# Split-float32r one-hot lookups for nine tables, a 26×26 pair product, and a re-interleaved schedule with reassigned PSUM banks

A Trainium2 kernel in raw Bass, reviewed for correctness before it was run.

## The reference

~~~python
import numpy as np
import jax
import jax.numpy as jnp
def _softmax(x, axis=-1):
    return jax.nn.softmax(x, axis=axis)
def _gelu(x):
    return jax.nn.gelu(x, approximate=True)
def _silu(x):
    return jax.nn.silu(x)
def _sigmoid(x):
    return jax.nn.sigmoid(x)
def _layernorm(x, axis=-1, eps=1e-05):
    m = jnp.mean(x, axis=axis, keepdims=True)
    v = jnp.var(x, axis=axis, keepdims=True)
    return (x - m) / jnp.sqrt(v + eps)
def _scatter_add(tgt, idx, src, axis=0):
    return tgt.at[idx].add(src)
def _segment_sum(src, seg, n):
    return jax.ops.segment_sum(src, seg, n)
kernel_name = 'mk_dlrm_tower_d1_rec_r8_b4df61'
def setup_inputs(seed: int=0):
    np.random.seed(seed)
    _w = jnp.asarray
    def _rec_inputs():
        import jax
        import jax.numpy as jnp
        _tk = jax.random.key(seed)
        ids = jnp.stack([jax.random.randint(jax.random.fold_in(_tk, 200 + f), (512,), 0, v, jnp.int32) for f, v in enumerate([1000, 125000, 1250, 1250, 12500, 1250, 12500, 12500, 12500, 1250, 1250, 1250, 1000, 1000, 12500, 1250, 12500, 12500, 1250, 1250, 12500, 1250, 1000, 1250, 1250, 1250])], axis=1)
        tbl_0 = 0.05 * jax.random.normal(jax.random.fold_in(_tk, 500 + 0), (1000, 128), jnp.float32)
        tbl_1 = 0.05 * jax.random.normal(jax.random.fold_in(_tk, 500 + 1), (125000, 128), jnp.float32)
        tbl_2 = 0.05 * jax.random.normal(jax.random.fold_in(_tk, 500 + 2), (1250, 128), jnp.float32)
        tbl_3 = 0.05 * jax.random.normal(jax.random.fold_in(_tk, 500 + 3), (1250, 128), jnp.float32)
        tbl_4 = 0.05 * jax.random.normal(jax.random.fold_in(_tk, 500 + 4), (12500, 128), jnp.float32)
        tbl_5 = 0.05 * jax.random.normal(jax.random.fold_in(_tk, 500 + 5), (1250, 128), jnp.float32)
        tbl_6 = 0.05 * jax.random.normal(jax.random.fold_in(_tk, 500 + 6), (12500, 128), jnp.float32)
        tbl_7 = 0.05 * jax.random.normal(jax.random.fold_in(_tk, 500 + 7), (12500, 128), jnp.float32)
        tbl_8 = 0.05 * jax.random.normal(jax.random.fold_in(_tk, 500 + 8), (12500, 128), jnp.float32)
        tbl_9 = 0.05 * jax.random.normal(jax.random.fold_in(_tk, 500 + 9), (1250, 128), jnp.float32)
        tbl_10 = 0.05 * jax.random.normal(jax.random.fold_in(_tk, 500 + 10), (1250, 128), jnp.float32)
        tbl_11 = 0.05 * jax.random.normal(jax.random.fold_in(_tk, 500 + 11), (1250, 128), jnp.float32)
        tbl_12 = 0.05 * jax.random.normal(jax.random.fold_in(_tk, 500 + 12), (1000, 128), jnp.float32)
        tbl_13 = 0.05 * jax.random.normal(jax.random.fold_in(_tk, 500 + 13), (1000, 128), jnp.float32)
        tbl_14 = 0.05 * jax.random.normal(jax.random.fold_in(_tk, 500 + 14), (12500, 128), jnp.float32)
        tbl_15 = 0.05 * jax.random.normal(jax.random.fold_in(_tk, 500 + 15), (1250, 128), jnp.float32)
        tbl_16 = 0.05 * jax.random.normal(jax.random.fold_in(_tk, 500 + 16), (12500, 128), jnp.float32)
        tbl_17 = 0.05 * jax.random.normal(jax.random.fold_in(_tk, 500 + 17), (12500, 128), jnp.float32)
        tbl_18 = 0.05 * jax.random.normal(jax.random.fold_in(_tk, 500 + 18), (1250, 128), jnp.float32)
        tbl_19 = 0.05 * jax.random.normal(jax.random.fold_in(_tk, 500 + 19), (1250, 128), jnp.float32)
        tbl_20 = 0.05 * jax.random.normal(jax.random.fold_in(_tk, 500 + 20), (12500, 128), jnp.float32)
        tbl_21 = 0.05 * jax.random.normal(jax.random.fold_in(_tk, 500 + 21), (1250, 128), jnp.float32)
        tbl_22 = 0.05 * jax.random.normal(jax.random.fold_in(_tk, 500 + 22), (1000, 128), jnp.float32)
        tbl_23 = 0.05 * jax.random.normal(jax.random.fold_in(_tk, 500 + 23), (1250, 128), jnp.float32)
        tbl_24 = 0.05 * jax.random.normal(jax.random.fold_in(_tk, 500 + 24), (1250, 128), jnp.float32)
        tbl_25 = 0.05 * jax.random.normal(jax.random.fold_in(_tk, 500 + 25), (1250, 128), jnp.float32)
        _rk = jax.random.fold_in(_tk, 7)
        r_dense_features = -0.000520686 + 1.00062 * jax.random.normal(jax.random.fold_in(_rk, 101), (512, 128), jnp.float32)
        W_top1 = 0.0405887 * jax.random.normal(jax.random.fold_in(_tk, 801), (607, 512), jnp.float32)
        W_top2 = 0.0441942 * jax.random.normal(jax.random.fold_in(_tk, 802), (512, 256), jnp.float32)
        W_top3 = 0.0625 * jax.random.normal(jax.random.fold_in(_tk, 803), (256, 1), jnp.float32)
        b_top1 = jnp.zeros((512,), jnp.float32)
        b_top2 = jnp.zeros((256,), jnp.float32)
        return (r_dense_features, ids, tbl_0, tbl_1, tbl_2, tbl_3, tbl_4, tbl_5, tbl_6, tbl_7, tbl_8, tbl_9, tbl_10, tbl_11, tbl_12, tbl_13, tbl_14, tbl_15, tbl_16, tbl_17, tbl_18, tbl_19, tbl_20, tbl_21, tbl_22, tbl_23, tbl_24, tbl_25, W_top1, b_top1, W_top2, b_top2, W_top3)
    r_dense_features, ids, tbl_0, tbl_1, tbl_2, tbl_3, tbl_4, tbl_5, tbl_6, tbl_7, tbl_8, tbl_9, tbl_10, tbl_11, tbl_12, tbl_13, tbl_14, tbl_15, tbl_16, tbl_17, tbl_18, tbl_19, tbl_20, tbl_21, tbl_22, tbl_23, tbl_24, tbl_25, W_top1, b_top1, W_top2, b_top2, W_top3 = _rec_inputs()
    def _L0_rec_setup():
        import jax, jax.numpy as jnp
        import numpy as np
        B, F, D = (2048, 26, 128)
        key = jax.random.key(seed)
        k1, k2 = jax.random.split(key)
        dense_features = jax.random.normal(k1, (B, D), dtype=jnp.float32)
        sparse_values = jax.random.normal(k2, (B, F, D), dtype=jnp.float32)
        return {'dense_features': dense_features, 'sparse_values': sparse_values}
    _L0_rec_all = _L0_rec_setup()
    _L0_rec_in = {k: v for k, v in _L0_rec_all.items() if k in ()}
    del _L0_rec_all
    return {'r_dense_features': r_dense_features, 'ids': ids, 'tbl_0': tbl_0, 'tbl_1': tbl_1, 'tbl_2': tbl_2, 'tbl_3': tbl_3, 'tbl_4': tbl_4, 'tbl_5': tbl_5, 'tbl_6': tbl_6, 'tbl_7': tbl_7, 'tbl_8': tbl_8, 'tbl_9': tbl_9, 'tbl_10': tbl_10, 'tbl_11': tbl_11, 'tbl_12': tbl_12, 'tbl_13': tbl_13, 'tbl_14': tbl_14, 'tbl_15': tbl_15, 'tbl_16': tbl_16, 'tbl_17': tbl_17, 'tbl_18': tbl_18, 'tbl_19': tbl_19, 'tbl_20': tbl_20, 'tbl_21': tbl_21, 'tbl_22': tbl_22, 'tbl_23': tbl_23, 'tbl_24': tbl_24, 'tbl_25': tbl_25, 'W_top1': W_top1, 'b_top1': b_top1, 'W_top2': W_top2, 'b_top2': b_top2, 'W_top3': W_top3}
def reference(r_dense_features, ids, tbl_0, tbl_1, tbl_2, tbl_3, tbl_4, tbl_5, tbl_6, tbl_7, tbl_8, tbl_9, tbl_10, tbl_11, tbl_12, tbl_13, tbl_14, tbl_15, tbl_16, tbl_17, tbl_18, tbl_19, tbl_20, tbl_21, tbl_22, tbl_23, tbl_24, tbl_25, W_top1, b_top1, W_top2, b_top2, W_top3):
    import jax
    import jax.numpy as jnp
    def _L0_rec_ref(dense_features, sparse_values):
        import jax, jax.numpy as jnp
        import numpy as np
        B, F, D = (2048, 26, 128)
        sd = jnp.einsum('bfd,bd->bf', sparse_values, dense_features)
        ss = jnp.einsum('bfd,bgd->bfg', sparse_values, sparse_values)
        iu, ju = jnp.triu_indices(F, k=1)
        pairs = ss[:, iu, ju]
        return jnp.concatenate([dense_features, sd, pairs], axis=1)
    e = jnp.stack([tbl_0[ids[:, 0]], tbl_1[ids[:, 1]], tbl_2[ids[:, 2]], tbl_3[ids[:, 3]], tbl_4[ids[:, 4]], tbl_5[ids[:, 5]], tbl_6[ids[:, 6]], tbl_7[ids[:, 7]], tbl_8[ids[:, 8]], tbl_9[ids[:, 9]], tbl_10[ids[:, 10]], tbl_11[ids[:, 11]], tbl_12[ids[:, 12]], tbl_13[ids[:, 13]], tbl_14[ids[:, 14]], tbl_15[ids[:, 15]], tbl_16[ids[:, 16]], tbl_17[ids[:, 17]], tbl_18[ids[:, 18]], tbl_19[ids[:, 19]], tbl_20[ids[:, 20]], tbl_21[ids[:, 21]], tbl_22[ids[:, 22]], tbl_23[ids[:, 23]], tbl_24[ids[:, 24]], tbl_25[ids[:, 25]]], axis=1)
    z = _L0_rec_ref(r_dense_features, e)
    z = z.reshape(z.shape[0], -1)
    h = jnp.concatenate([z, r_dense_features], axis=1)
    h = jnp.maximum(h @ W_top1 + b_top1, 0.0)
    h = jnp.maximum(h @ W_top2 + b_top2, 0.0)
    y = h @ W_top3
    return y
_drawn_inputs = setup_inputs
def setup_inputs(seed=0):
    import zlib
    import numpy as np
    out = dict(_drawn_inputs(seed))
    spreads = {'b_top1': (0.0, 0.1), 'b_top2': (0.0, 0.1)}
    factors = {}
    for name, (base, spread) in spreads.items():
        noise = np.random.default_rng([zlib.crc32(name.encode()), seed]).standard_normal(out[name].shape)
        drawn = base * np.exp(spread * noise) if base else spread * noise
        out[name] = jnp.asarray(drawn.astype(out[name].dtype))
    for name, factor in factors.items():
        out[name] = (out[name] * factor).astype(out[name].dtype)
    return out
~~~

## The kernel before

This version passed the check below.

~~~python
import concourse.bass as bass
from concourse import mybir
from contextlib import ExitStack
def dlrm_tower(nc, dense_t, ids, ids_t, tables, w1, b1_t, w2, b2_t, w3_t, out):
    fp32 = mybir.dt.float32
    i32 = mybir.dt.int32
    ALU = mybir.AluOpType
    ACT = mybir.ActivationFunctionType
    P = 128
    D, B = dense_t.shape
    F = len(tables)
    N = F + 1
    SLOT = 32
    TILES = B // P
    H1, H2 = w2.shape
    H1B, H2B = H1 // P, H2 // P
    PAIRS = N * (N - 1) // 2
    KC = 3
    KP = PAIRS // KC
    PAIR0 = [g * (N - 1) - g * (g - 1) // 2 for g in range(N)]
    HALF = SLOT // 2
    BY_PRODUCT = [f for f in (0, 12, 13, 22, 23, 24) if tables[f].shape[0] <= 10 * P]
    GATHERED = [f for f in range(F) if f not in BY_PRODUCT]
    GROUP = 4
    GROUPS = [GATHERED[i:i + GROUP] for i in range(0, len(GATHERED), GROUP)]
    NG = len(GROUPS)
    def full(f):
        return tables[f].shape[0] // P
    def chunks(f):
        rows = tables[f].shape[0]
        return [P] * full(f) + ([rows % P] if rows % P else [])
    MAXC = max(len(chunks(f)) for f in BY_PRODUCT)
    SIZES = sorted({tables[f].shape[0] for f in BY_PRODUCT})
    TBUF = 3
    OBUF = 8
    JBUF = 3
    JOBS = []
    flips = [(t, g) for t in range(TILES) for g in range(NG)]
    for n in range(len(BY_PRODUCT)):
        JOBS.append(("product", n, None))
        for _ in range(2):
            JOBS.append(("flip", *flips.pop(0)))
    for t in range(TILES):
        while flips and flips[0][0] <= t:
            JOBS.append(("flip", *flips.pop(0)))
        for stage in ("gram", "turn", "layer1", "layer2", "layer3"):
            JOBS.append((stage, t, None))
    COLUMN_JOBS = [j for j in JOBS if j[0] in ("product", "flip")]
    def column_jobs_for(t):
        return 1 + max(n for n, j in enumerate(COLUMN_JOBS) if j[0] == "product" or j[1] <= t)
    def runs(group):
        found = []
        for i, f in enumerate(group):
            if found and found[-1][1] + found[-1][2] == f:
                found[-1][2] += 1
            else:
                found.append([i, f, 1])
        return found
    with ExitStack() as ctx:
        def sb(name, shape, dt=fp32):
            return ctx.enter_context(nc.sbuf_tensor(name, shape, dt))
        def ps(name, shape):
            return ctx.enter_context(nc.psum_tensor(name, shape, fp32))
        def sem(name):
            return ctx.enter_context(nc.semaphore(name))
        index = sb("index", [P, TILES, F], i32)
        id_row = sb("id_row", [P, len(BY_PRODUCT), B], i32)
        row_of = {s: sb(f"row_of_{s}", [P, MAXC]) for s in SIZES}
        table = sb("table", [P, TBUF, MAXC, D])
        onehot = sb("onehot", [P, OBUF, B])
        rows = sb("rows", [P, TILES, len(GATHERED), D])
        et = sb("et", [P, B, SLOT])
        dense = sb("dense", [P, B])
        ident = sb("ident", [P, P])
        w1d = sb("w1d", [P, 2, H1])
        w1s = sb("w1s", [P, H1])
        w1p = sb("w1p", [KP, KC, H1])
        w2s = sb("w2s", [P, H1B, H2])
        w3s = sb("w3s", [P, H2B])
        b1s = sb("b1s", [P, H1B])
        b2s = sb("b2s", [P, H2B])
        gram_t = sb("gram_t", [P, F, SLOT])
        pairs = sb("pairs", [P, PAIRS])
        pairs_t = sb("pairs_t", [KP, KC, P])
        h1 = sb("h1", [P, H1B, P])
        h2 = sb("h2", [P, H2B, P])
        y = sb("y", [1, B])
        job_ps = ps("job_ps", [P, JBUF, 512])
        gram_ps = ps("gram_ps", [P, 2, 512])
        z_ps = ps("z_ps", [P, 512])
        h1_ps = ps("h1_ps", [P, 2, 512])
        index_loaded = sem("index_loaded")
        id_row_loaded = [sem(f"id_row_loaded_{n}") for n in range(len(BY_PRODUCT))]
        table_loaded = [sem(f"table_loaded_{n}") for n in range(len(BY_PRODUCT))]
        dense_loaded = sem("dense_loaded")
        w1d_loaded = sem("w1d_loaded")
        w1p_loaded = sem("w1p_loaded")
        w2_loaded = sem("w2_loaded")
        small_loaded = sem("small_loaded")
        gathered = [[sem(f"gathered_{t}_{g}") for g in range(NG)] for t in range(TILES)]
        ident_zeroed = sem("ident_zeroed")
        ident_ready = sem("ident_ready")
        row_of_ready = sem("row_of_ready")
        pad_zeroed = sem("pad_zeroed")
        dense_placed = sem("dense_placed")
        w1_summed = sem("w1_summed")
        onehot_ready = sem("onehot_ready")
        onehot_used = sem("onehot_used")
        flip_done = sem("flip_done")
        job_drained = sem("job_drained")
        gram_done = sem("gram_done")
        gram_turned = sem("gram_turned")
        pairs_packed = sem("pairs_packed")
        pairs_turned = sem("pairs_turned")
        pairs_t_ready = sem("pairs_t_ready")
        h1_done = sem("h1_done")
        h1_ready = sem("h1_ready")
        h2_done = sem("h2_done")
        h2_ready = sem("h2_ready")
        y_done = sem("y_done")
        y_ready = sem("y_ready")
        stored = sem("stored")
        def chunks_before(n):
            return sum(len(chunks(f)) for f in BY_PRODUCT[:n])
        block = ctx.enter_context(nc.Block())
        @block.sync
        def _(sp):
            sp.dma_start(index[:], ids.rearrange("(t p) f -> p t f", p=P)).then_inc(index_loaded, 16)
            for n, f in enumerate(BY_PRODUCT):
                sp.dma_start(id_row[:, n, :], ids_t[f:f + 1, :].to_broadcast([P, B])).then_inc(id_row_loaded[n], 16)
                if n >= TBUF:
                    sp.wait_ge(onehot_used, chunks_before(n - TBUF + 1))
                c, rest = full(f), tables[f].shape[0] % P
                sp.dma_start(table[:, n % TBUF, 0:c, :],
                             tables[f][0:c * P, :].rearrange("(p c) d -> p c d", c=c)).then_inc(table_loaded[n], 16)
                if rest:
                    sp.dma_start(table[0:rest, n % TBUF, c, :], tables[f][c * P:c * P + rest, :])\
                      .then_inc(table_loaded[n], 16)
            sp.wait_ge(y_ready, TILES)
            sp.dma_start(out.rearrange("b a -> a b"), y[:]).then_inc(stored, 16)
            sp.wait_ge(stored, 16)
        @block.gpsimd
        def _(pool):
            nc.gpsimd.memset(ident[:], 0.0).then_inc(ident_zeroed, 1)
            for s in SIZES:
                c = s // P
                nc.gpsimd.iota(row_of[s][:, 0:c], [[1, c]], base=0, channel_multiplier=c,
                               allow_small_or_imprecise_dtypes=True).then_inc(row_of_ready, 1)
                nc.gpsimd.iota(row_of[s][:, c:c + 1], [[0, 1]], base=c * P, channel_multiplier=1,
                               allow_small_or_imprecise_dtypes=True).then_inc(row_of_ready, 1)
            pool.wait_ge(ident_zeroed, 1)
            nc.gpsimd.affine_select(out=ident[:], in_=ident[:], compare_op=ALU.not_equal, fill=1.0, base=0,
                                    pattern=[[-1, P]], channel_multiplier=1).then_inc(ident_ready, 1)
            pool.wait_ge(index_loaded, 16)
            for t in range(TILES):
                for g, group in enumerate(GROUPS):
                    for i, f in enumerate(group):
                        nc.gpsimd.indirect_dma_start(
                            rows[:, t, g * GROUP + i, :], None, tables[f],
                            bass.IndirectOffsetOnAxis(index[:, t, f:f + 1], 0)).then_inc(gathered[t][g], 16)
        @block.vector
        def _(dve):
            nc.vector.memset(et[:, :, N:SLOT], 0.0).then_inc(pad_zeroed, 1)
            dve.wait_ge(row_of_ready, 2 * len(SIZES))
            done = [0]
            def make_onehots(n, f):
                dve.wait_ge(id_row_loaded[n], 16)
                for c, k in enumerate(chunks(f)):
                    if done[0] >= OBUF:
                        dve.wait_ge(onehot_used, done[0] - OBUF + 1)
                    nc.vector.tensor_scalar(onehot[0:k, done[0] % OBUF, :], id_row[0:k, n, :],
                                            row_of[tables[f].shape[0]][0:k, c:c + 1], None,
                                            ALU.is_equal).then_inc(onehot_ready, 1)
                    done[0] += 1
            def pack_pairs(t):
                dve.wait_ge(gram_done, t + 1)
                if t:
                    dve.wait_ge(pairs_packed, F * t)
                nc.vector.transpose(
                    gram_t[:].rearrange("p g (k i) -> p g k i", k=2),
                    gram_ps[:, :, 0:HALF * N].rearrange("p k (i g) -> p g k i", g=N)[:, 0:F])\
                    .then_inc(gram_turned, 1)
                dve.wait_ge(gram_turned, t + 1)
                if t:
                    dve.wait_ge(pairs_turned, t)
                for g in range(F):
                    nc.vector.tensor_copy(pairs[:, PAIR0[g]:PAIR0[g] + F - g],
                                          gram_t[:, g, g + 1:N]).then_inc(pairs_packed, 1)
            for kind, a, b in JOBS:
                if kind == "product":
                    make_onehots(a, BY_PRODUCT[a])
                    if a == 0:
                        dve.wait_ge(w1d_loaded, 32)
                        nc.vector.tensor_tensor(w1s[:], w1d[:, 0, :], w1d[:, 1, :], ALU.add).then_inc(w1_summed, 1)
                elif kind == "gram":
                    pack_pairs(a)
        @block.scalar
        def _(act):
            act.dma_start(dense[:], dense_t).then_inc(dense_loaded, 16)
            act.dma_start(w1d[:, 0, :], w1[0:P, :]).then_inc(w1d_loaded, 16)
            act.dma_start(w1d[:, 1, :], w1[P + PAIRS:, :]).then_inc(w1d_loaded, 16)
            act.dma_start(w1p[:], w1[P:P + PAIRS, :].rearrange("(c p) n -> p c n", p=KP)).then_inc(w1p_loaded, 16)
            act.dma_start(w2s[:], w2.rearrange("(c p) n -> p c n", p=P)).then_inc(w2_loaded, 16)
            act.dma_start(b1s[:], b1_t).then_inc(small_loaded, 16)
            act.dma_start(b2s[:], b2_t).then_inc(small_loaded, 16)
            act.dma_start(w3s[:], w3_t).then_inc(small_loaded, 16)
            act.wait_ge(dense_loaded, 16)
            nc.scalar.activation(et[:, :, 0], dense[:], ACT.Copy).then_inc(dense_placed, 1)
            drained = 0
            for kind, a, b in JOBS:
                if kind == "product":
                    act.wait_ge(onehot_used, chunks_before(a + 1))
                    nc.scalar.activation(et[:, :, BY_PRODUCT[a] + 1], job_ps[:, drained % JBUF, :],
                                         ACT.Copy).then_inc(job_drained, 1)
                    drained += 1
                elif kind == "flip":
                    act.wait_ge(flip_done, NG * a + b + 1)
                    found = runs(GROUPS[b])
                    for i, f, k in found:
                        copy = nc.scalar.activation(
                            et[:, a * P:(a + 1) * P, f + 1:f + 1 + k].rearrange("p b f -> p f b"),
                            job_ps[:, drained % JBUF, i * P:(i + k) * P].rearrange("p (f b) -> p f b", b=P),
                            ACT.Copy)
                    copy.then_inc(job_drained, 1)
                    drained += 1
                elif kind == "turn":
                    act.wait_ge(pairs_turned, a + 1)
                    if a:
                        act.wait_ge(h1_done, 2 * a)
                    nc.scalar.activation(pairs_t[:].rearrange("p c b -> p (c b)"), z_ps[0:KP, 0:KC * P],
                                         ACT.Copy).then_inc(pairs_t_ready, 1)
                elif kind == "layer1":
                    if a == 0:
                        act.wait_ge(small_loaded, 48)
                    else:
                        act.wait_ge(h2_done, a)
                    for m in range(H1B):
                        act.wait_ge(h1_done, 2 * a + m // 2 + 1)
                        nc.scalar.activation(h1[:, m, :], h1_ps[:, m // 2, (m % 2) * P:(m % 2 + 1) * P],
                                             ACT.Relu, bias=b1s[:, m:m + 1]).then_inc(h1_ready, 1)
                elif kind == "layer2":
                    act.wait_ge(h2_done, a + 1)
                    if a:
                        act.wait_ge(y_done, a)
                    for m in range(H2B):
                        nc.scalar.activation(h2[:, m, :], z_ps[:, m * P:(m + 1) * P], ACT.Relu,
                                             bias=b2s[:, m:m + 1]).then_inc(h2_ready, 1)
                elif kind == "layer3":
                    act.wait_ge(y_done, a + 1)
                    nc.scalar.activation(y[:, a * P:(a + 1) * P], h1_ps[0:1, 0, 0:P], ACT.Copy)\
                      .then_inc(y_ready, 1)
        @block.tensor
        def _(pe):
            pe.wait_ge(ident_ready, 1)
            jobs = 0
            for kind, a, b in JOBS:
                if kind in ("product", "flip"):
                    bank = jobs % JBUF
                    if jobs >= JBUF:
                        pe.wait_ge(job_drained, jobs - JBUF + 1)
                    jobs += 1
                if kind == "product":
                    rest = tables[BY_PRODUCT[a]].shape[0] % P
                    pe.wait_ge(table_loaded[a], 32 if rest else 16)
                    sizes = chunks(BY_PRODUCT[a])
                    for c, k in enumerate(sizes):
                        used = chunks_before(a) + c
                        pe.wait_ge(onehot_ready, used + 1)
                        nc.tensor.matmul(job_ps[:, bank, :], table[0:k, a % TBUF, c, :],
                                         onehot[0:k, used % OBUF, :], start=c == 0,
                                         stop=c == len(sizes) - 1).then_inc(onehot_used, 1)
                elif kind == "flip":
                    pe.wait_ge(gathered[a][b], 16 * len(GROUPS[b]))
                    for i in range(len(GROUPS[b])):
                        flip = nc.tensor.transpose(job_ps[:, bank, i * P:(i + 1) * P],
                                                   rows[:, a, b * GROUP + i, :], ident[:])
                    flip.then_inc(flip_done, 1)
                elif kind == "gram":
                    pe.wait_ge(job_drained, column_jobs_for(a))
                    if a == 0:
                        pe.wait_ge(dense_placed, 1)
                        pe.wait_ge(pad_zeroed, 1)
                    else:
                        pe.wait_ge(gram_turned, a)
                    for q in range(P // SLOT):
                        for i in range(SLOT):
                            e = et[:, a * P + q * SLOT + i, :]
                            o = (i % HALF) * N
                            gram = nc.tensor.matmul(gram_ps[q * SLOT:(q + 1) * SLOT, i // HALF, o:o + N],
                                                    e, e[:, 0:N], start=True, stop=True)
                    gram.then_inc(gram_done, 1)
                elif kind == "turn":
                    if a:
                        pe.wait_ge(h2_ready, H2B * a)
                    for c in range(KC):
                        pe.wait_ge(pairs_packed, F * a + sum(PAIR0[g] < (c + 1) * KP for g in range(F)))
                        turn = nc.tensor.transpose(z_ps[0:KP, c * P:(c + 1) * P],
                                                   pairs[:, c * KP:(c + 1) * KP], ident[:])
                    turn.then_inc(pairs_turned, 1)
                elif kind == "layer1":
                    if a == 0:
                        pe.wait_ge(w1_summed, 1)
                        pe.wait_ge(dense_loaded, 16)
                        pe.wait_ge(w1p_loaded, 16)
                    else:
                        pe.wait_ge(y_ready, a)
                    for m in range(H1B):
                        o = h1_ps[:, m // 2, (m % 2) * P:(m % 2 + 1) * P]
                        nc.tensor.matmul(o, w1s[:, m * P:(m + 1) * P], dense[:, a * P:(a + 1) * P],
                                         start=True, stop=False)
                        if m == 0:
                            pe.wait_ge(pairs_t_ready, a + 1)
                        for c in range(KC):
                            layer = nc.tensor.matmul(o, w1p[:, c, m * P:(m + 1) * P], pairs_t[:, c, :],
                                                     start=False, stop=c == KC - 1)
                        if m % 2:
                            layer.then_inc(h1_done, 1)
                elif kind == "layer2":
                    if a == 0:
                        pe.wait_ge(w2_loaded, 16)
                    for m in range(H2B):
                        for c in range(H1B):
                            if m == 0:
                                pe.wait_ge(h1_ready, H1B * a + c + 1)
                            layer = nc.tensor.matmul(z_ps[:, m * P:(m + 1) * P], w2s[:, c, m * P:(m + 1) * P],
                                                     h1[:, c, :], start=c == 0, stop=c == H1B - 1)
                    layer.then_inc(h2_done, 1)
                else:
                    pe.wait_ge(h2_ready, H2B * (a + 1))
                    if a == 0:
                        pe.wait_ge(small_loaded, 48)
                    for c in range(H2B):
                        layer = nc.tensor.matmul(h1_ps[0:1, 0, 0:P], w3s[:, c:c + 1], h2[:, c, :],
                                                 start=c == 0, stop=c == H2B - 1)
                    layer.then_inc(y_done, 1)
def kernel(**inputs):
    import numpy as np
    import concourse.bacc as bacc
    from concourse.bass_utils import run_bass_kernel_spmd
    def columns(v):
        return v.reshape(-1, 128).T
    given = {
        "dense_t": np.asarray(inputs["r_dense_features"]).T,
        "ids": np.asarray(inputs["ids"]),
        "ids_t": np.asarray(inputs["ids"]).T,
        **{f"tbl_{f}": np.asarray(inputs[f"tbl_{f}"]) for f in range(26)},
        "w1": np.asarray(inputs["W_top1"]),
        "b1_t": columns(np.asarray(inputs["b_top1"])),
        "w2": np.asarray(inputs["W_top2"]),
        "b2_t": columns(np.asarray(inputs["b_top2"])),
        "w3_t": columns(np.asarray(inputs["W_top3"])),
    }
    nc = bacc.Bacc("TRN2", target_bir_lowering=False, num_devices=1)
    arrays, aps = {}, {}
    for name, array in given.items():
        arrays[name] = np.ascontiguousarray(array)
        aps[name] = nc.dram_tensor(name, arrays[name].shape, mybir.dt.from_np(arrays[name].dtype),
                                   kind="ExternalInput").ap()
    out = nc.dram_tensor("out", (512, 1), mybir.dt.float32, kind="ExternalOutput").ap()
    dlrm_tower(nc, aps["dense_t"], aps["ids"], aps["ids_t"], [aps[f"tbl_{f}"] for f in range(26)],
               aps["w1"], aps["b1_t"], aps["w2"], aps["b2_t"], aps["w3_t"], out)
    return run_bass_kernel_spmd(nc, [arrays], core_ids=[0]).results[0]["out"]
~~~

## The change

Nine small tables are now looked up by one-hot product. Each table is split into a rounded high part (ScalarE) and a residual low part (VectorE), so two fast float32r matmuls per chunk recover nearly full fp32 precision. The pair product drops to 26 stationary and 26 moving columns, which allows a tighter `et` slot. Its PSUM is double-buffered and it is issued in blocks of 32 samples, so the next tile's products are issued around the current tile's turn, ahead of its layer 1. Layer 1's activation is shared between ScalarE and VectorE through two separate banks, `h_ps` and `z_ps`.

~~~diff
--- before.py
+++ after.py
@@ -2,25 +2,27 @@
 from concourse import mybir
 from contextlib import ExitStack
 def dlrm_tower(nc, dense_t, ids, ids_t, tables, w1, b1_t, w2, b2_t, w3_t, out):
     fp32 = mybir.dt.float32
+    fp32r = mybir.dt.float32r
     i32 = mybir.dt.int32
     ALU = mybir.AluOpType
     ACT = mybir.ActivationFunctionType
     P = 128
     D, B = dense_t.shape
     F = len(tables)
     N = F + 1
-    SLOT = 32
+    BLOCK = 32
+    SLOT = 28
     TILES = B // P
     H1, H2 = w2.shape
     H1B, H2B = H1 // P, H2 // P
     PAIRS = N * (N - 1) // 2
     KC = 3
     KP = PAIRS // KC
     PAIR0 = [g * (N - 1) - g * (g - 1) // 2 for g in range(N)]
-    HALF = SLOT // 2
-    BY_PRODUCT = [f for f in (0, 12, 13, 22, 23, 24) if tables[f].shape[0] <= 10 * P]
+    HALF = BLOCK // 2
+    BY_PRODUCT = [f for f in (0, 12, 13, 22, 23, 24, 25, 11, 10) if tables[f].shape[0] <= 10 * P]
     GATHERED = [f for f in range(F) if f not in BY_PRODUCT]
     GROUP = 4
     GROUPS = [GATHERED[i:i + GROUP] for i in range(0, len(GATHERED), GROUP)]
     NG = len(GROUPS)
@@ -30,22 +32,40 @@
         rows = tables[f].shape[0]
         return [P] * full(f) + ([rows % P] if rows % P else [])
     MAXC = max(len(chunks(f)) for f in BY_PRODUCT)
     SIZES = sorted({tables[f].shape[0] for f in BY_PRODUCT})
-    TBUF = 3
+    TBUF = 2
+    IBUF = 4
     OBUF = 8
-    JBUF = 3
+    JBUF = 2
+    GBUF = 2
     JOBS = []
-    flips = [(t, g) for t in range(TILES) for g in range(NG)]
+    flips = [("flip", t, g) for t in range(TILES) for g in range(NG)]
     for n in range(len(BY_PRODUCT)):
         JOBS.append(("product", n, None))
-        for _ in range(2):
-            JOBS.append(("flip", *flips.pop(0)))
+        if n > 0:
+            JOBS += [flips.pop(0)]
+            if n % 4 == 3:
+                JOBS += [flips.pop(0)]
+    while flips[0][1] == 0:
+        JOBS.append(flips.pop(0))
+    GQ = BLOCK
+    grams = [[("gram", t, q) for q in range(P // GQ)] for t in range(TILES)]
+    JOBS += grams[0]
     for t in range(TILES):
-        while flips and flips[0][0] <= t:
-            JOBS.append(("flip", *flips.pop(0)))
-        for stage in ("gram", "turn", "layer1", "layer2", "layer3"):
-            JOBS.append((stage, t, None))
+        flip = [flips.pop(0) for _ in range(len(flips)) if flips[0][1] == t + 1]
+        JOBS += flip
+        if t + 1 < TILES:
+            JOBS += grams[t + 1][:-1]
+        JOBS.append(("turn", t, None))
+        if t + 1 < TILES:
+            JOBS += grams[t + 1][-1:]
+        JOBS.append(("layer1", t, None))
+        JOBS += flips[:1]
+        JOBS.append(("layer2", t, None))
+        JOBS += flips[1:2]
+        JOBS.append(("layer3", t, None))
+        flips = flips[2:]
     COLUMN_JOBS = [j for j in JOBS if j[0] in ("product", "flip")]
     def column_jobs_for(t):
         return 1 + max(n for n, j in enumerate(COLUMN_JOBS) if j[0] == "product" or j[1] <= t)
     def runs(group):
@@ -63,12 +83,14 @@
             return ctx.enter_context(nc.psum_tensor(name, shape, fp32))
         def sem(name):
             return ctx.enter_context(nc.semaphore(name))
         index = sb("index", [P, TILES, F], i32)
-        id_row = sb("id_row", [P, len(BY_PRODUCT), B], i32)
+        id_row = sb("id_row", [P, IBUF, B], i32)
         row_of = {s: sb(f"row_of_{s}", [P, MAXC]) for s in SIZES}
         table = sb("table", [P, TBUF, MAXC, D])
-        onehot = sb("onehot", [P, OBUF, B])
+        table_hi = sb("table_hi", [P, TBUF, MAXC, D], fp32r)
+        table_lo = sb("table_lo", [P, TBUF, MAXC, D], fp32r)
+        onehot = sb("onehot", [P, OBUF, B], fp32r)
         rows = sb("rows", [P, TILES, len(GATHERED), D])
         et = sb("et", [P, B, SLOT])
         dense = sb("dense", [P, B])
         ident = sb("ident", [P, P])
@@ -78,18 +100,18 @@
         w2s = sb("w2s", [P, H1B, H2])
         w3s = sb("w3s", [P, H2B])
         b1s = sb("b1s", [P, H1B])
         b2s = sb("b2s", [P, H2B])
-        gram_t = sb("gram_t", [P, F, SLOT])
+        gram_t = sb("gram_t", [P, F, BLOCK])
         pairs = sb("pairs", [P, PAIRS])
         pairs_t = sb("pairs_t", [KP, KC, P])
         h1 = sb("h1", [P, H1B, P])
         h2 = sb("h2", [P, H2B, P])
         y = sb("y", [1, B])
         job_ps = ps("job_ps", [P, JBUF, 512])
-        gram_ps = ps("gram_ps", [P, 2, 512])
+        gram_ps = ps("gram_ps", [P, GBUF, 2, 512])
         z_ps = ps("z_ps", [P, 512])
-        h1_ps = ps("h1_ps", [P, 2, 512])
+        h_ps = ps("h_ps", [P, 512])
         index_loaded = sem("index_loaded")
         id_row_loaded = [sem(f"id_row_loaded_{n}") for n in range(len(BY_PRODUCT))]
         table_loaded = [sem(f"table_loaded_{n}") for n in range(len(BY_PRODUCT))]
         dense_loaded = sem("dense_loaded")
@@ -100,9 +122,11 @@
         gathered = [[sem(f"gathered_{t}_{g}") for g in range(NG)] for t in range(TILES)]
         ident_zeroed = sem("ident_zeroed")
         ident_ready = sem("ident_ready")
         row_of_ready = sem("row_of_ready")
-        pad_zeroed = sem("pad_zeroed")
+        gram_ps_zeroed = sem("gram_ps_zeroed")
+        hi_ready = sem("hi_ready")
+        lo_ready = sem("lo_ready")
         dense_placed = sem("dense_placed")
         w1_summed = sem("w1_summed")
         onehot_ready = sem("onehot_ready")
         onehot_used = sem("onehot_used")
@@ -113,30 +137,38 @@
         pairs_packed = sem("pairs_packed")
         pairs_turned = sem("pairs_turned")
         pairs_t_ready = sem("pairs_t_ready")
         h1_done = sem("h1_done")
-        h1_ready = sem("h1_ready")
+        h1_low_ready = sem("h1_low_ready")
+        h1_high_ready = sem("h1_high_ready")
         h2_done = sem("h2_done")
         h2_ready = sem("h2_ready")
         y_done = sem("y_done")
         y_ready = sem("y_ready")
         stored = sem("stored")
+        def parts(f, *held):
+            c, rest = full(f), tables[f].shape[0] % P
+            yield P, tables[f][0:c * P, :].rearrange("(p c) d -> p c d", c=c), 0, *(h[:, 0:c, :] for h in held)
+            if rest:
+                yield rest, tables[f][c * P:c * P + rest, :], 1, *(h[0:rest, c, :] for h in held)
+        def parts_before(n):
+            return sum(len(list(parts(f))) for f in BY_PRODUCT[:n])
         def chunks_before(n):
             return sum(len(chunks(f)) for f in BY_PRODUCT[:n])
         block = ctx.enter_context(nc.Block())
         @block.sync
         def _(sp):
             sp.dma_start(index[:], ids.rearrange("(t p) f -> p t f", p=P)).then_inc(index_loaded, 16)
             for n, f in enumerate(BY_PRODUCT):
-                sp.dma_start(id_row[:, n, :], ids_t[f:f + 1, :].to_broadcast([P, B])).then_inc(id_row_loaded[n], 16)
+                if n >= IBUF:
+                    sp.wait_ge(onehot_ready, chunks_before(n - IBUF + 1))
+                sp.dma_start(id_row[:, n % IBUF, :], ids_t[f:f + 1, :].to_broadcast([P, B]))\
+                  .then_inc(id_row_loaded[n], 16)
                 if n >= TBUF:
-                    sp.wait_ge(onehot_used, chunks_before(n - TBUF + 1))
-                c, rest = full(f), tables[f].shape[0] % P
-                sp.dma_start(table[:, n % TBUF, 0:c, :],
-                             tables[f][0:c * P, :].rearrange("(p c) d -> p c d", c=c)).then_inc(table_loaded[n], 16)
-                if rest:
-                    sp.dma_start(table[0:rest, n % TBUF, c, :], tables[f][c * P:c * P + rest, :])\
-                      .then_inc(table_loaded[n], 16)
+                    sp.wait_ge(hi_ready, parts_before(n - TBUF + 1))
+                    sp.wait_ge(lo_ready, parts_before(n - TBUF + 1))
+                for r0, part, _, dst in parts(f, table[:, n % TBUF]):
+                    sp.dma_start(dst, part).then_inc(table_loaded[n], 16)
             sp.wait_ge(y_ready, TILES)
             sp.dma_start(out.rearrange("b a -> a b"), y[:]).then_inc(stored, 16)
             sp.wait_ge(stored, 16)
         @block.gpsimd
@@ -159,42 +191,63 @@
                             rows[:, t, g * GROUP + i, :], None, tables[f],
                             bass.IndirectOffsetOnAxis(index[:, t, f:f + 1], 0)).then_inc(gathered[t][g], 16)
         @block.vector
         def _(dve):
-            nc.vector.memset(et[:, :, N:SLOT], 0.0).then_inc(pad_zeroed, 1)
             dve.wait_ge(row_of_ready, 2 * len(SIZES))
             done = [0]
+            def make_low_part(n, f):
+                if n >= TBUF:
+                    dve.wait_ge(onehot_used, chunks_before(n - TBUF + 1))
+                for _, _, i, whole, hi, lo in parts(f, table[:, n % TBUF], table_hi[:, n % TBUF],
+                                                    table_lo[:, n % TBUF]):
+                    dve.wait_ge(hi_ready, parts_before(n) + i + 1)
+                    nc.vector.tensor_tensor(lo, whole, hi.bitcast(fp32), ALU.subtract).then_inc(lo_ready, 1)
             def make_onehots(n, f):
                 dve.wait_ge(id_row_loaded[n], 16)
+                if n == 0:
+                    make_low_part(n, f)
                 for c, k in enumerate(chunks(f)):
                     if done[0] >= OBUF:
                         dve.wait_ge(onehot_used, done[0] - OBUF + 1)
-                    nc.vector.tensor_scalar(onehot[0:k, done[0] % OBUF, :], id_row[0:k, n, :],
+                    nc.vector.tensor_scalar(onehot[0:k, done[0] % OBUF, :], id_row[0:k, n % IBUF, :],
                                             row_of[tables[f].shape[0]][0:k, c:c + 1], None,
                                             ALU.is_equal).then_inc(onehot_ready, 1)
                     done[0] += 1
             def pack_pairs(t):
-                dve.wait_ge(gram_done, t + 1)
+                dve.wait_ge(gram_done, P // GQ * (t + 1))
                 if t:
                     dve.wait_ge(pairs_packed, F * t)
                 nc.vector.transpose(
                     gram_t[:].rearrange("p g (k i) -> p g k i", k=2),
-                    gram_ps[:, :, 0:HALF * N].rearrange("p k (i g) -> p g k i", g=N)[:, 0:F])\
+                    gram_ps[:, t % GBUF, :, 0:HALF * F].rearrange("p k (i g) -> p g k i", g=F))\
                     .then_inc(gram_turned, 1)
                 dve.wait_ge(gram_turned, t + 1)
                 if t:
                     dve.wait_ge(pairs_turned, t)
                 for g in range(F):
                     nc.vector.tensor_copy(pairs[:, PAIR0[g]:PAIR0[g] + F - g],
-                                          gram_t[:, g, g + 1:N]).then_inc(pairs_packed, 1)
+                                          gram_t[:, g, g:F]).then_inc(pairs_packed, 1)
             for kind, a, b in JOBS:
                 if kind == "product":
                     make_onehots(a, BY_PRODUCT[a])
+                    if a + 1 < len(BY_PRODUCT):
+                        make_low_part(a + 1, BY_PRODUCT[a + 1])
                     if a == 0:
+                        nc.vector.memset(gram_ps[:], 0.0).then_inc(gram_ps_zeroed, 1)
                         dve.wait_ge(w1d_loaded, 32)
                         nc.vector.tensor_tensor(w1s[:], w1d[:, 0, :], w1d[:, 1, :], ALU.add).then_inc(w1_summed, 1)
-                elif kind == "gram":
+                elif kind == "gram" and b == P // GQ - 1:
                     pack_pairs(a)
+                elif kind == "layer1":
+                    dve.wait_ge(h1_done, 2 * a + 2)
+                    if a:
+                        dve.wait_ge(h2_done, a)
+                    else:
+                        dve.wait_ge(small_loaded, 48)
+                    for m in range(H1B // 2, H1B):
+                        o = (m - H1B // 2) * P
+                        nc.vector.tensor_scalar(h1[:, m, :], z_ps[:, o:o + P], b1s[:, m:m + 1], 0.0,
+                                                ALU.add, ALU.max).then_inc(h1_high_ready, 1)
         @block.scalar
         def _(act):
             act.dma_start(dense[:], dense_t).then_inc(dense_loaded, 16)
             act.dma_start(w1d[:, 0, :], w1[0:P, :]).then_inc(w1d_loaded, 16)
@@ -203,12 +256,21 @@
             act.dma_start(w2s[:], w2.rearrange("(c p) n -> p c n", p=P)).then_inc(w2_loaded, 16)
             act.dma_start(b1s[:], b1_t).then_inc(small_loaded, 16)
             act.dma_start(b2s[:], b2_t).then_inc(small_loaded, 16)
             act.dma_start(w3s[:], w3_t).then_inc(small_loaded, 16)
+            def make_high_part(n, f):
+                act.wait_ge(table_loaded[n], 16 * len(list(parts(f))))
+                if n >= TBUF:
+                    act.wait_ge(onehot_used, chunks_before(n - TBUF + 1))
+                for _, _, _, whole, hi in parts(f, table[:, n % TBUF], table_hi[:, n % TBUF]):
+                    nc.scalar.activation(hi, whole, ACT.Copy).then_inc(hi_ready, 1)
+            drained = 0
+            make_high_part(0, BY_PRODUCT[0])
             act.wait_ge(dense_loaded, 16)
             nc.scalar.activation(et[:, :, 0], dense[:], ACT.Copy).then_inc(dense_placed, 1)
-            drained = 0
             for kind, a, b in JOBS:
+                if kind == "product" and a + 1 < len(BY_PRODUCT):
+                    make_high_part(a + 1, BY_PRODUCT[a + 1])
                 if kind == "product":
                     act.wait_ge(onehot_used, chunks_before(a + 1))
                     nc.scalar.activation(et[:, :, BY_PRODUCT[a] + 1], job_ps[:, drained % JBUF, :],
                                          ACT.Copy).then_inc(job_drained, 1)
@@ -233,22 +295,22 @@
                     if a == 0:
                         act.wait_ge(small_loaded, 48)
                     else:
                         act.wait_ge(h2_done, a)
-                    for m in range(H1B):
-                        act.wait_ge(h1_done, 2 * a + m // 2 + 1)
-                        nc.scalar.activation(h1[:, m, :], h1_ps[:, m // 2, (m % 2) * P:(m % 2 + 1) * P],
-                                             ACT.Relu, bias=b1s[:, m:m + 1]).then_inc(h1_ready, 1)
+                    act.wait_ge(h1_done, 2 * a + 1)
+                    for m in range(H1B // 2):
+                        nc.scalar.activation(h1[:, m, :], h_ps[:, m * P:(m + 1) * P],
+                                             ACT.Relu, bias=b1s[:, m:m + 1]).then_inc(h1_low_ready, 1)
                 elif kind == "layer2":
                     act.wait_ge(h2_done, a + 1)
                     if a:
                         act.wait_ge(y_done, a)
                     for m in range(H2B):
-                        nc.scalar.activation(h2[:, m, :], z_ps[:, m * P:(m + 1) * P], ACT.Relu,
+                        nc.scalar.activation(h2[:, m, :], h_ps[:, m * P:(m + 1) * P], ACT.Relu,
                                              bias=b2s[:, m:m + 1]).then_inc(h2_ready, 1)
                 elif kind == "layer3":
                     act.wait_ge(y_done, a + 1)
-                    nc.scalar.activation(y[:, a * P:(a + 1) * P], h1_ps[0:1, 0, 0:P], ACT.Copy)\
+                    nc.scalar.activation(y[:, a * P:(a + 1) * P], z_ps[0:1, 0:P], ACT.Copy)\
                       .then_inc(y_ready, 1)
         @block.tensor
         def _(pe):
             pe.wait_ge(ident_ready, 1)
@@ -259,40 +321,42 @@
                     if jobs >= JBUF:
                         pe.wait_ge(job_drained, jobs - JBUF + 1)
                     jobs += 1
                 if kind == "product":
-                    rest = tables[BY_PRODUCT[a]].shape[0] % P
-                    pe.wait_ge(table_loaded[a], 32 if rest else 16)
+                    pe.wait_ge(hi_ready, parts_before(a + 1))
+                    pe.wait_ge(lo_ready, parts_before(a + 1))
                     sizes = chunks(BY_PRODUCT[a])
                     for c, k in enumerate(sizes):
                         used = chunks_before(a) + c
                         pe.wait_ge(onehot_ready, used + 1)
-                        nc.tensor.matmul(job_ps[:, bank, :], table[0:k, a % TBUF, c, :],
-                                         onehot[0:k, used % OBUF, :], start=c == 0,
+                        nc.tensor.matmul(job_ps[:, bank, :], table_hi[0:k, a % TBUF, c, :],
+                                         onehot[0:k, used % OBUF, :], start=c == 0, stop=False)
+                        nc.tensor.matmul(job_ps[:, bank, :], table_lo[0:k, a % TBUF, c, :],
+                                         onehot[0:k, used % OBUF, :], start=False,
                                          stop=c == len(sizes) - 1).then_inc(onehot_used, 1)
                 elif kind == "flip":
                     pe.wait_ge(gathered[a][b], 16 * len(GROUPS[b]))
                     for i in range(len(GROUPS[b])):
                         flip = nc.tensor.transpose(job_ps[:, bank, i * P:(i + 1) * P],
                                                    rows[:, a, b * GROUP + i, :], ident[:])
                     flip.then_inc(flip_done, 1)
                 elif kind == "gram":
-                    pe.wait_ge(job_drained, column_jobs_for(a))
-                    if a == 0:
-                        pe.wait_ge(dense_placed, 1)
-                        pe.wait_ge(pad_zeroed, 1)
-                    else:
-                        pe.wait_ge(gram_turned, a)
-                    for q in range(P // SLOT):
-                        for i in range(SLOT):
-                            e = et[:, a * P + q * SLOT + i, :]
-                            o = (i % HALF) * N
-                            gram = nc.tensor.matmul(gram_ps[q * SLOT:(q + 1) * SLOT, i // HALF, o:o + N],
-                                                    e, e[:, 0:N], start=True, stop=True)
+                    if b == 0:
+                        pe.wait_ge(job_drained, column_jobs_for(a))
+                        if a == 0:
+                            pe.wait_ge(dense_placed, 1)
+                            pe.wait_ge(gram_ps_zeroed, 1)
+                        if a >= GBUF:
+                            pe.wait_ge(gram_turned, a - GBUF + 1)
+                    for i in range(GQ):
+                        e = et[:, a * P + b * GQ + i, :]
+                        o = (i % HALF) * F
+                        gram = nc.tensor.matmul(gram_ps[b * GQ:b * GQ + F, a % GBUF, i // HALF, o:o + F],
+                                                e[:, 1:N], e[:, 0:F], start=True, stop=True)
                     gram.then_inc(gram_done, 1)
                 elif kind == "turn":
                     if a:
-                        pe.wait_ge(h2_ready, H2B * a)
+                        pe.wait_ge(y_ready, a)
                     for c in range(KC):
                         pe.wait_ge(pairs_packed, F * a + sum(PAIR0[g] < (c + 1) * KP for g in range(F)))
                         turn = nc.tensor.transpose(z_ps[0:KP, c * P:(c + 1) * P],
                                                    pairs[:, c * KP:(c + 1) * KP], ident[:])
@@ -302,11 +366,13 @@
                         pe.wait_ge(w1_summed, 1)
                         pe.wait_ge(dense_loaded, 16)
                         pe.wait_ge(w1p_loaded, 16)
                     else:
-                        pe.wait_ge(y_ready, a)
+                        pe.wait_ge(h2_ready, H2B * a)
                     for m in range(H1B):
-                        o = h1_ps[:, m // 2, (m % 2) * P:(m % 2 + 1) * P]
+                        if m == H1B // 2:
+                            pe.wait_ge(pairs_t_ready, a + 1)
+                        o = (h_ps if m < H1B // 2 else z_ps)[:, (m % 2) * P:(m % 2 + 1) * P]
                         nc.tensor.matmul(o, w1s[:, m * P:(m + 1) * P], dense[:, a * P:(a + 1) * P],
                                          start=True, stop=False)
                         if m == 0:
                             pe.wait_ge(pairs_t_ready, a + 1)
@@ -319,19 +385,21 @@
                     if a == 0:
                         pe.wait_ge(w2_loaded, 16)
                     for m in range(H2B):
                         for c in range(H1B):
-                            if m == 0:
-                                pe.wait_ge(h1_ready, H1B * a + c + 1)
-                            layer = nc.tensor.matmul(z_ps[:, m * P:(m + 1) * P], w2s[:, c, m * P:(m + 1) * P],
+                            if m == 0 and c == 0:
+                                pe.wait_ge(h1_low_ready, H1B // 2 * (a + 1))
+                            elif m == 0 and c >= H1B // 2:
+                                pe.wait_ge(h1_high_ready, H1B // 2 * (a - 1) + c + 1)
+                            layer = nc.tensor.matmul(h_ps[:, m * P:(m + 1) * P], w2s[:, c, m * P:(m + 1) * P],
                                                      h1[:, c, :], start=c == 0, stop=c == H1B - 1)
                     layer.then_inc(h2_done, 1)
                 else:
                     pe.wait_ge(h2_ready, H2B * (a + 1))
                     if a == 0:
                         pe.wait_ge(small_loaded, 48)
                     for c in range(H2B):
-                        layer = nc.tensor.matmul(h1_ps[0:1, 0, 0:P], w3s[:, c:c + 1], h2[:, c, :],
+                        layer = nc.tensor.matmul(z_ps[0:1, 0:P], w3s[:, c:c + 1], h2[:, c, :],
                                                  start=c == 0, stop=c == H2B - 1)
                     layer.then_inc(y_done, 1)
 def kernel(**inputs):
     import numpy as np
~~~

## The check

The check is the build for the chip, then a run in the instruction-level simulator with its race detector on. The run must end, and the outputs must be finite and agree with the reference within bounds. The ways it can end:

A. it passes
B. a data race: two accesses to the same memory (SBUF, PSUM or DRAM) that nothing orders, a PSUM bank conflict among them
C. a semaphore race: a wait that different increments can meet, or an increment or clear that is not ordered with a wait and can change what the wait sees
D. deadlock or hang: instructions wait on each other for ever, whether the build finds the cycle, the simulator stops, or the run times out
E. NaN or inf turns up in an output or on the way
F. wrong values: finite, but they differ from the reference by more than the check allows
G. a read of memory that was never written or still holds another tile's data, or an access out of bounds
H. the build refuses the kernel: no space, an operand or instruction that the hardware rules do not allow, or a check of the builder such as low-precision accumulation
I. the chip stops the program with an error

## The review, before the run

**Job list.** There are 9 products, 17 gathered tables, 5 groups and 20 flips. The product loop pops ten flips (tiles 0 and 1). Two tile-2 flips then go into t=0 and the remaining three at t=1. Tile 3 splits the same way, two in t=1 and three at t=2. In the comprehension with `flips[0][1] == t + 1`, the t=2 range is 3 and exactly three are popped, so an empty list is never indexed. `column_jobs_for` gives 18, 19, 24 and 29, and each of those jobs precedes its gram in every engine's order.

**Split tables.**
- Every table has two parts, so `parts_before(n)` is 2n. `chunks_before` runs 0, 8, 16, 24, 32, 42, 52, 62, 72, 82.
- `table` slot n%2 is reloaded only after `hi_ready` and `lo_ready` cover product n-2.
- `table_hi` and `table_lo` are overwritten after `onehot_used` reaches `chunks_before(n - TBUF + 1)`. That increment sits on the low matmul, which follows the high one in PE order.
- VectorE's read of `hi` precedes its overwrite through `lo_ready`, PE and `onehot_used`.
- `id_row` slot n%4 waits for all one-hots of product n-4.

**Deadlock among products.** The low part of product n is made before its one-hots. The tenth one-hot of a ten-chunk table needs only early chunks of the same product used (done=51 needs 44). PE can run those, since both parts are ready. ScalarE's `make_high_part(a+1)` before draining product a needs only product a-1 finished and a load that depends on product a-1's parts. No cycle.

**Job banks.** `JBUF = 2` is used identically by PE and ScalarE, with `jobs - JBUF + 1` as the wait.

**Gram.**
- Output row r is feature column r+1 of `et` and moving column g is 0..25. After the 32×32 transpose, `gram_t[:, g, g:F]` is pairs (g, g+1..26), 26-g values, matching `PAIR0`.
- 16×26 = 416 columns fit one bank.
- Rows 26–31 of each block are read by the transpose but not written by matmuls. The `gram_ps` memset covers them and PE waits on `gram_ps_zeroed`. Per the PSUM page of the Trainium skill, a start clears bits and not data, so they stay zero, and no copy consumes them.
- `et` column 27 is neither written nor read.
- `gram_done` is 4 per tile. Buffer reuse waits `gram_turned >= a-1`.

**z_ps.** Turn a waits `y_ready >= a`. Layer 1's upper half waits `pairs_t_ready`. Layer 3 follows the `h1_high_ready >= 2a+2` wait in layer 2. Each prior reader is finished.

**h_ps.** Layer 1 waits `h2_ready >= 2a`. Layer 2 waits `h1_low_ready >= 2(a+1)`. ScalarE reads it while PE writes only other banks.

**h1, h2, pairs, pairs_t.** Both `h1` writers wait `h2_done >= a`. `h2` waits `y_done`, `pairs` waits `pairs_turned`, and `pairs_t` waits `h1_done >= 2a`. The separate low and high semaphores keep two engines from meeting one wait.

**VectorE order.** `pack_pairs(t+1)` precedes layer 1 of t. It needs turn t and `gram(t+1,3)`, both ahead of layer 1 on PE, so nothing waits backwards.

**Space.** PSUM uses 2+4+1+1 = 8 banks. SBUF is about 178 KB per partition, less than before.

**Dtypes and numerics.** Both operands of the product matmuls are float32r and every writer writes float32r. The outputs start at partition 0 and cover 128 partitions. The one-hot is exact, and the residual restores what rounding removed. The moving width is 512, one bank. The first high matmul alone has `start`.

**Least trust.** The float32r path deserves it: whether the builder accepts VectorE and ScalarE writing float32r, the `bitcast` read, and K of 104 or 98. The padded gram rows come second. Nothing in the code contradicts either.

Chances: A 82%, B 4%, C 1%, D 3%, E 1%, F 3%, G 1%, H 4%, I 1%.

Forecast: A

## The result

The version passed the check.

## An earlier try

An earlier version of this change failed with a data race:

~~~text
PsumBankConflict: PSUM bank conflict (core 0): PE WRITE(h_ps) and the earlier Activation READ(h_ps) both use PSUM bank 7, partitions 0-31, and nothing orders them: the earlier instruction is Activation instruction #51 and engine PE is only synchronized with Activation instructions through #50. Two engines may not access one 2048-byte PSUM bank within the same 32-partition quadrant at the same time, reads included and whether or not their bytes overlap (here partitions 0-127 on Activation and 0-127 on PE): the bank is one single-ported RAM per partition and the hardware does not arbitrate. On trn2 the NEFF runs to completion and NRT reports TRAINIUM_NC_ERROR_TYPE_PSUM_COLLISION (NRT_EXEC_COMPLETED_WITH_ERR, code 1004), a colliding read can return corrupted data and a colliding Activation or DVE write is mostly dropped; measured for every pairing of a PE write, an Activation read or write and a DVE read or write in one block, clean across quadrants and across banks. Order the two with a semaphore wait, or put them on different banks. (neuron-cc's scheduler fences such pairs, in a pass concourse does not run; Tile serializes the accesses to each PSUM bank.)
[cut]
~~~

From that version to this one:

~~~diff
--- before.py
+++ after.py
@@ -386,9 +386,9 @@
                         pe.wait_ge(w2_loaded, 16)
                     for m in range(H2B):
                         for c in range(H1B):
-                            if m == 0 and c < H1B // 2:
-                                pe.wait_ge(h1_low_ready, H1B // 2 * a + c + 1)
-                            elif m == 0:
+                            if m == 0 and c == 0:
+                                pe.wait_ge(h1_low_ready, H1B // 2 * (a + 1))
+                            elif m == 0 and c >= H1B // 2:
                                 pe.wait_ge(h1_high_ready, H1B // 2 * (a - 1) + c + 1)
                             layer = nc.tensor.matmul(h_ps[:, m * P:(m + 1) * P], w2s[:, c, m * P:(m + 1) * P],
                                                      h1[:, c, :], start=c == 0, stop=c == H1B - 1)
~~~

## Which parts matter

Each of these was run through the same check:

- the change without its part at lines 181 to 211 (from `gram_ps[:, :, 0:HALF * N].rearrange("p k (i g) -> p g k i", g=N)[:, 0:`) of the kernel before: was refused by the build ("IndexError: slice (Some(0), Some(432), None) for dimension 2 is out of range [0, 2] for [128, 2, 2, 512] /   line 406, in kernel: dlrm_tower(nc, aps["dense_t"], aps["ids"], aps["ids_t"], [aps[f"tbl_{f}"] for f in range(26)], /   line 193, in dlrm_tower: @block.vector")

## Why

The place nearest to failure was layer 2's first wait on PE. Layer 2 now accumulates into `h_ps`, the bank from which ScalarE reads the low half of layer 1. The PE line `pe.wait_ge(h1_low_ready, H1B // 2 * (a + 1))` at `m == 0 and c == 0` asks for 2(a+1). That counts both ScalarE layer-1 Relu reads of this tile, since each reads one 128-column slice of `h_ps` and increments once.

The earlier try waited for `H1B // 2 * a + c + 1`, which is 2a+1 at c=0. Only the first Relu was then known to be finished. PE could write `h_ps[:, 0:P]` while the second Relu was still reading `h_ps[:, P:2P]`. The bytes are disjoint but the bank is shared. The tool reported exactly that pair on bank 7, with PE ordered only "through #50" of ScalarE. The wait change is the whole difference between that version and this one, so it decides the point.

The kernel before also waited chunk by chunk, on `h1_ready`, and that was safe. There layer 2 wrote `z_ps` while ScalarE read `h1_ps`. Moving layer 2's output into the bank being drained made a data-ready wait too weak as a bank-free wait.

The rest of `h_ps` holds as follows. Layer 1 of the next tile waits `h2_ready` at `H2B * a`, so both layer-2 activations have finished reading.

`z_ps` is handed on in a ring. The turn waits `y_ready`, and layer 1's upper half waits `pairs_t_ready`. Layer 3 comes after layer 2's c=3 wait, where `h1_high_ready` must reach 2a+2. That counts both VectorE reads. Layer 2 may start while VectorE reads `z_ps`, because it writes another bank. A `h1_high_ready` wait one smaller at c=3 would leave VectorE's last read unordered with layer 3 (not run).

`gram_ps` has two buffers. Tile a ≥ 2 waits `gram_turned` at a-1, which is the transpose of tile a-2. Rows 26–31 of each 32-row block are never written by the 26-row products, but the transpose reads them. The memset, ordered by `gram_ps_zeroed`, gives them values. Without it the transpose would read unwritten PSUM (not run).

The reads in `pack_pairs` must change together with the pair layout and the buffer shape. Row r is feature r+1 and column g is feature g, so `gram_t[:, g, g:F]` holds the 26-g pairs that `PAIR0` expects. The run that kept the old lines 181 to 211 was refused: `0:HALF * N` fell on the two-bank axis of size 2, which the new buffer axis had pushed from position 1 to position 2. That shows the slice depends on the new four-axis `gram_ps`, and nothing about ordering.

For the split tables, reuse of `table` waits `hi_ready` and `lo_ready`, and reuse of `table_hi` and `table_lo` waits `onehot_used`. That increment sits on the low matmul, the later of each pair. No wait in the products closes a cycle: the high and low parts of product a+1 wait for PE through product a-1, and the one-hots of product a, which VectorE makes before that low part, wait for at most the first two chunks of product a.

The evidence does not say how much accuracy the low part contributes, how much margin the numerics have, or which of the other waits are strictly needed. No run without them reached the simulator.

## On a chip

The pass leaves open whether float32r rounding and matmul accuracy on silicon match the simulator; nothing shown settles that. The untouched rows 26–31 rest on firmer ground, since the Trainium skill's PSUM page reports trn2 measurements in which the inactive partitions of a written quadrant keep their data.

## The review in hindsight

The forecast was right. The step that decided it was the `h_ps` paragraph: "Layer 2 waits `h1_low_ready >= 2(a+1)`. ScalarE reads it while PE writes only other banks." That is the exact wait whose smaller value made the earlier try race. The job counts, the `chunks_before` values and the `z_ps` chain also hold.

One real flaw is the ranking of risk. "The float32r path deserves it" put the least trust on dtype acceptance. `h_ps`, a bank that ScalarE reads and PE then overwrites since layer 2's output moved into it, got three short sentences. Comparing the wait count with the number of ScalarE layer-1 reads of `h_ps`, two per tile, would have shown that one increment fewer at c=0 is a bank conflict even though the columns are disjoint. The review gave the correct value without saying why a per-chunk wait, which the kernel before used safely, would no longer do.

## What to carry to other kernels

When a change moves a matmul's output into another PSUM bank, recheck every wait that guarded only the data being consumed. If the operand was drained from that same bank, the first write must be ordered after all the earlier accesses by other engines to that bank in the same partition quadrants, even those at other columns. Count those accesses and compare with the wait value at the first write. When a buffer gains an axis, recheck every slice of it in the same step.
